# Attention scores issued one chunk earlier on the tensor engine, and the first head group's output evacuated earlier, in the three-step loop

A Trainium2 kernel in raw Bass, reviewed for correctness before it was run.

## The reference

~~~python
import numpy as np
import jax
import jax.numpy as jnp
def _softmax(x, axis=-1):
    return jax.nn.softmax(x, axis=axis)
def _gelu(x):
    return jax.nn.gelu(x, approximate=True)
def _silu(x):
    return jax.nn.silu(x)
def _sigmoid(x):
    return jax.nn.sigmoid(x)
def _layernorm(x, axis=-1, eps=1e-05):
    m = jnp.mean(x, axis=axis, keepdims=True)
    v = jnp.var(x, axis=axis, keepdims=True)
    return (x - m) / jnp.sqrt(v + eps)
def _scatter_add(tgt, idx, src, axis=0):
    return tgt.at[idx].add(src)
def _segment_sum(src, seg, n):
    return jax.ops.segment_sum(src, seg, n)
kernel_name = 'mk_adj_resnorm_d4_adj_r2_f75899'
def setup_inputs(seed: int=0):
    np.random.seed(seed)
    _w = jnp.asarray
    def _rec_inputs():
        import jax
        import jax.numpy as jnp
        _gk = jax.random.key(seed)
        x = 7.22e-05 + 1 * jax.random.normal(jax.random.fold_in(_gk, 1), (16, 512, 256), jnp.float32)
        _a = jax.random.bernoulli(jax.random.fold_in(_gk, 2), 0.03125, (512, 512))
        _af = _a.astype(jnp.float32)
        adj = _af
        return (x, adj)
    x, adj = _rec_inputs()
    def _L0_gnn_setup():
        import jax, jax.numpy as jnp
        import numpy as np
        B, N, D = (8, 1024, 256)
        key = jax.random.key(seed)
        k1, k2, k3, k4, k5 = jax.random.split(key, 5)
        neuron_states = jax.random.normal(k1, (B, N, D), dtype=jnp.float32)
        adjacency = jax.random.randint(k2, (N, N), 0, 2).astype(jnp.float32)
        scale = 1.0 / np.sqrt(D)
        Wq = jax.random.normal(k3, (D, D), dtype=jnp.float32) * scale
        Wk = jax.random.normal(k4, (D, D), dtype=jnp.float32) * scale
        Wv = jax.random.normal(k5, (D, D), dtype=jnp.float32) * scale
        return {'neuron_states': neuron_states, 'adjacency': adjacency, 'Wq': Wq, 'Wk': Wk, 'Wv': Wv}
    _L0_gnn_all = _L0_gnn_setup()
    _L0_gnn_in = {k: v for k, v in _L0_gnn_all.items() if k in ('Wq', 'Wk', 'Wv')}
    del _L0_gnn_all
    def _L1_gnn_setup():
        import jax, jax.numpy as jnp
        import numpy as np
        B, N, F_IN, F_OUT = (16, 1024, 256, 256)
        key = jax.random.key(seed)
        k1, k2, k3 = jax.random.split(key, 3)
        x = jax.random.normal(k1, (B, N, F_IN), dtype=jnp.float32)
        adj = jax.random.uniform(k2, (N, N), dtype=jnp.float32)
        bound = np.sqrt(6.0 / F_OUT)
        weight = jax.random.uniform(k3, (F_IN, F_OUT), dtype=jnp.float32, minval=-bound, maxval=bound)
        bias = jnp.zeros((F_OUT,), dtype=jnp.float32)
        return {'x': x, 'adj': adj, 'weight': weight, 'bias': bias}
    _L1_gnn_all = _L1_gnn_setup()
    _L1_gnn_in = {k: v for k, v in _L1_gnn_all.items() if k in ('weight', 'bias')}
    del _L1_gnn_all
    def _L2_gnn_setup():
        import jax, jax.numpy as jnp
        import numpy as np
        B, N, D, T = (64, 128, 256, 3)
        def _lin(v, W, b):
            return jnp.einsum('...i,oi->...o', v, W) + b
        key = jax.random.key(seed)
        ks = jax.random.split(key, 12)
        s2 = 1.0 / np.sqrt(2 * D)
        s1 = 1.0 / np.sqrt(D)
        return {'x': jax.random.normal(ks[0], (B, N, D), jnp.float32), 'in_mat': jax.random.uniform(ks[1], (N, N), jnp.float32) / N, 'out_mat': jax.random.uniform(ks[2], (N, N), jnp.float32) / N, 'w3_w': jax.random.normal(ks[3], (D, 2 * D), jnp.float32) * s2, 'w3_b': jnp.zeros((D,), jnp.float32), 'u3_w': jax.random.normal(ks[4], (D, D), jnp.float32) * s1, 'u3_b': jnp.zeros((D,), jnp.float32), 'w4_w': jax.random.normal(ks[5], (D, 2 * D), jnp.float32) * s2, 'w4_b': jnp.zeros((D,), jnp.float32), 'w5_w': jax.random.normal(ks[6], (D, 2 * D), jnp.float32) * s2, 'w5_b': jnp.zeros((D,), jnp.float32), 'u5_w': jax.random.normal(ks[7], (D, D), jnp.float32) * s1, 'u5_b': jnp.zeros((D,), jnp.float32)}
    _L2_gnn_all = _L2_gnn_setup()
    _L2_gnn_in = {k: v for k, v in _L2_gnn_all.items() if k in ('w3_w', 'w3_b', 'u3_w', 'u3_b', 'w4_w', 'w4_b', 'w5_w', 'w5_b', 'u5_w', 'u5_b')}
    del _L2_gnn_all
    def _L3_gnn_setup():
        import jax, jax.numpy as jnp
        import numpy as np
        B, N, D, H = (4, 1024, 256, 8)
        HD = D // H
        key = jax.random.key(seed)
        ks = jax.random.split(key, 10)
        x = jax.random.normal(ks[0], (B, N, D), dtype=jnp.float32)
        adj = (jax.random.uniform(ks[1], (N, N)) < 0.1).astype(jnp.float32)
        s = 1.0 / np.sqrt(D)
        Wq = jax.random.normal(ks[2], (D, D), dtype=jnp.float32) * s
        Wk = jax.random.normal(ks[3], (D, D), dtype=jnp.float32) * s
        Wv = jax.random.normal(ks[4], (D, D), dtype=jnp.float32) * s
        Wo = jax.random.normal(ks[5], (D, D), dtype=jnp.float32) * s
        bq = jnp.zeros((D,), jnp.float32)
        bk = jnp.zeros((D,), jnp.float32)
        bv = jnp.zeros((D,), jnp.float32)
        bo = jnp.zeros((D,), jnp.float32)
        return {'x': x, 'adj': adj, 'Wq': Wq, 'bq': bq, 'Wk': Wk, 'bk': bk, 'Wv': Wv, 'bv': bv, 'Wo': Wo, 'bo': bo}
    _L3_gnn_all = _L3_gnn_setup()
    _L3_gnn_in = {k: v for k, v in _L3_gnn_all.items() if k in ('Wq', 'bq', 'Wk', 'bk', 'Wv', 'bv', 'Wo', 'bo')}
    del _L3_gnn_all
    return {'x': x, 'adj': adj, 'L0_gnn_Wq': _L0_gnn_in['Wq'], 'L0_gnn_Wk': _L0_gnn_in['Wk'], 'L0_gnn_Wv': _L0_gnn_in['Wv'], 'L1_gnn_weight': _L1_gnn_in['weight'], 'L1_gnn_bias': _L1_gnn_in['bias'], 'L2_gnn_w3_w': _L2_gnn_in['w3_w'], 'L2_gnn_w3_b': _L2_gnn_in['w3_b'], 'L2_gnn_u3_w': _L2_gnn_in['u3_w'], 'L2_gnn_u3_b': _L2_gnn_in['u3_b'], 'L2_gnn_w4_w': _L2_gnn_in['w4_w'], 'L2_gnn_w4_b': _L2_gnn_in['w4_b'], 'L2_gnn_w5_w': _L2_gnn_in['w5_w'], 'L2_gnn_w5_b': _L2_gnn_in['w5_b'], 'L2_gnn_u5_w': _L2_gnn_in['u5_w'], 'L2_gnn_u5_b': _L2_gnn_in['u5_b'], 'L3_gnn_Wq': _L3_gnn_in['Wq'], 'L3_gnn_bq': _L3_gnn_in['bq'], 'L3_gnn_Wk': _L3_gnn_in['Wk'], 'L3_gnn_bk': _L3_gnn_in['bk'], 'L3_gnn_Wv': _L3_gnn_in['Wv'], 'L3_gnn_bv': _L3_gnn_in['bv'], 'L3_gnn_Wo': _L3_gnn_in['Wo'], 'L3_gnn_bo': _L3_gnn_in['bo']}
def reference(x, adj, L0_gnn_Wq, L0_gnn_Wk, L0_gnn_Wv, L1_gnn_weight, L1_gnn_bias, L2_gnn_w3_w, L2_gnn_w3_b, L2_gnn_u3_w, L2_gnn_u3_b, L2_gnn_w4_w, L2_gnn_w4_b, L2_gnn_w5_w, L2_gnn_w5_b, L2_gnn_u5_w, L2_gnn_u5_b, L3_gnn_Wq, L3_gnn_bq, L3_gnn_Wk, L3_gnn_bk, L3_gnn_Wv, L3_gnn_bv, L3_gnn_Wo, L3_gnn_bo):
    import jax
    import jax.numpy as jnp
    def _L0_gnn_ref(neuron_states, adjacency, Wq, Wk, Wv):
        import jax, jax.numpy as jnp
        import numpy as np
        B, N, D = (8, 1024, 256)
        q = jnp.einsum('bnd,ed->bne', neuron_states, Wq)
        k = jnp.einsum('bnd,ed->bne', neuron_states, Wk)
        v = jnp.einsum('bnd,ed->bne', neuron_states, Wv)
        rel = jnp.einsum('bnd,bmd->bnm', q, k)
        rel = adjacency.T[None, :, :] * rel
        rel = rel / jnp.linalg.norm(rel, axis=2, keepdims=True)
        return jnp.einsum('bnm,bmd->bnd', rel, v)
    def _L1_gnn_ref(x, adj, weight, bias):
        import jax, jax.numpy as jnp
        import numpy as np
        B, N, F_IN, F_OUT = (16, 1024, 256, 256)
        deg = adj.sum(axis=1)
        deg_inv_sqrt = jnp.where(deg > 0, jax.lax.rsqrt(deg), 0.0)
        norm_adj = adj * deg_inv_sqrt[:, None] * deg_inv_sqrt[None, :]
        support = jnp.einsum('bni,io->bno', x, weight)
        output = jnp.einsum('nm,bmo->bno', norm_adj, support)
        return output + bias
    def _L2_gnn_ref(x, in_mat, out_mat, w3_w, w3_b, u3_w, u3_b, w4_w, w4_b, w5_w, w5_b, u5_w, u5_b):
        import jax, jax.numpy as jnp
        import numpy as np
        B, N, D, T = (64, 128, 256, 3)
        def _lin(v, W, b):
            return jnp.einsum('...i,oi->...o', v, W) + b
        h = x
        for _ in range(T):
            a_in = jnp.einsum('nm,bmd->bnd', in_mat, h)
            a_out = jnp.einsum('nm,bmd->bnd', out_mat, h)
            av = jnp.concatenate([a_in, a_out], axis=-1)
            z = jax.nn.sigmoid(_lin(av, w3_w, w3_b) + _lin(h, u3_w, u3_b))
            r = jax.nn.sigmoid(_lin(av, w4_w, w4_b) + _lin(h, u3_w, u3_b))
            hv = jnp.tanh(_lin(av, w5_w, w5_b) + _lin(r * h, u5_w, u5_b))
            h = (1.0 - z) * h + z * hv
        return h
    def _L3_gnn_ref(x, adj, Wq, bq, Wk, bk, Wv, bv, Wo, bo):
        import jax, jax.numpy as jnp
        import numpy as np
        B, N, D, H = (4, 1024, 256, 8)
        HD = D // H
        b, n, d = x.shape
        q = (x @ Wq + bq).reshape(b, n, H, HD)
        k = (x @ Wk + bk).reshape(b, n, H, HD)
        v = (x @ Wv + bv).reshape(b, n, H, HD)
        scores = jnp.einsum('bqhd,bkhd->bhqk', q, k) / jnp.sqrt(jnp.float32(HD))
        scores = scores + (1.0 - adj)[None, None, :, :] * -1000000000.0
        attn = jax.nn.softmax(scores, axis=-1)
        out = jnp.einsum('bhqk,bkhd->bqhd', attn, v).reshape(b, n, d)
        return out @ Wo + bo
    x = _layernorm(x + _L0_gnn_ref(x, adj, L0_gnn_Wq, L0_gnn_Wk, L0_gnn_Wv), axis=-1)
    x = _layernorm(x + _L1_gnn_ref(x, adj, L1_gnn_weight, L1_gnn_bias), axis=-1)
    x = _layernorm(x + _L2_gnn_ref(x, adj, adj, L2_gnn_w3_w, L2_gnn_w3_b, L2_gnn_u3_w, L2_gnn_u3_b, L2_gnn_w4_w, L2_gnn_w4_b, L2_gnn_w5_w, L2_gnn_w5_b, L2_gnn_u5_w, L2_gnn_u5_b), axis=-1)
    x = _layernorm(x + _L3_gnn_ref(x, adj, L3_gnn_Wq, L3_gnn_bq, L3_gnn_Wk, L3_gnn_bk, L3_gnn_Wv, L3_gnn_bv, L3_gnn_Wo, L3_gnn_bo), axis=-1)
    return x
_drawn_inputs = setup_inputs
def setup_inputs(seed=0):
    import zlib
    import numpy as np
    out = dict(_drawn_inputs(seed))
    spreads = {'L1_gnn_bias': (0.0, 0.1),
     'L2_gnn_w3_b': (0.0, 0.1),
     'L2_gnn_u3_b': (0.0, 0.267),
     'L2_gnn_w4_b': (0.0, 2.0),
     'L2_gnn_w5_b': (0.0, 0.1),
     'L2_gnn_u5_b': (0.0, 0.1),
     'L3_gnn_bq': (0.0, 0.279),
     'L3_gnn_bk': (0.0, 2.0),
     'L3_gnn_bv': (0.0, 0.1),
     'L3_gnn_bo': (0.0, 0.1)}
    factors = {}
    for name, (base, spread) in spreads.items():
        noise = np.random.default_rng([zlib.crc32(name.encode()), seed]).standard_normal(out[name].shape)
        drawn = base * np.exp(spread * noise) if base else spread * noise
        out[name] = jnp.asarray(drawn.astype(out[name].dtype))
    for name, factor in factors.items():
        out[name] = (out[name] * factor).astype(out[name].dtype)
    return out
~~~

## The kernel before

This version passed the check below.

Parts that the change does not touch are left out, as marked.

~~~python
import numpy as np
from contextlib import ExitStack
import concourse.bass as bass
from concourse import mybir
F32 = mybir.dt.float32
F32R = mybir.dt.float32r
ALU = mybir.AluOpType
ACT = mybir.ActivationFunctionType
AX = mybir.AxisListType
P = 128
STEPS = 3
HEADS = 8
EPS = 1e-5
NEG = 1.0e9
def gnn_stack(nc, x, x_t, adj, wq0, wk0, wv0, w1, b1, w3, bw3, u3, bu3, w4, bw4, w5, bw5, u5, bu5,
              wq, bq, wk, bk, wv, bv, wo, bo, out):
    B, N, D = x.shape
    NT = N // P
    DT = D // P
    HD = D // HEADS
    UNIT = 2 * DT * N
    CHUNKS = 16
    TILES = 2 * CHUNKS
    RING = 10
    SLOTS = 6
# ... lines 26 to 29 left out
    with ExitStack() as ctx:
        def sb(name, shape, dt=F32):
            return ctx.enter_context(nc.sbuf_tensor(name, shape, dt))
        def sem(name):
            return ctx.enter_context(nc.semaphore(name))
# ... lines 35 to 38 left out
        W = {n: sb(f"W_{n}", [P, 2, DT, D], F32R) for n in wnames}
# ... lines 40 to 73 left out
        H, L = 0, 1
        XNS = rview(0, NT, D)
        HTS = rview(1, DT, N)
        AB0 = rview(2, DT, N)
        AB1 = rview(3, DT, N)
        UB, RELH, RELL = HTS, whole(3), whole(2)
        SRC = rview(4, 4, N, units=2)
        OT = rview(4, DT, N)
        STK = rview(6, 2, N, units=2)
        X3T = rview(7, DT, N)
        SC = fview(0, RING, N)
        X4 = fview(0, NT, D)
        LATER = RING * N
        REL = fview(LATER, NT, N)
        hT = fview(LATER, DT, N)
        tr = thv = fview(LATER + DT * N, DT, N)
        XS = fview(LATER + DT * N, NT, D)
        tz = fview(LATER + 2 * DT * N, DT, N)
        XIN = fview(LATER + 2 * DT * N, NT, D)
        XT = fview(LATER + 3 * DT * N, DT, N)
        xg, x3 = xn[:, 0], xn[:, 1]
        ps = ctx.enter_context(nc.psum_tensor("ps", [P, 8, N], F32))
        PT_BANK, O_BANK = 6, 7
        QK_BANK = (6, 7, 4, 5)
        CHAIN_G, CHAIN_T, CHAIN_O = 2 * 6 + 2 + 8 * STEPS, 4, 4
# ... lines 99 to 106 left out
        VIA_PSUM = ["g0", "wv0", "w4", "wd", "w5", "u3", "u5"]
        WT_BANK = [4, 5, 6, 7, 0, 1, 2]
        DIRECT = ["w1", "wk", "wv", "wo", "wq"]
        s_act = sem("setup_act"); s_dve = sem("setup_dve"); s_pe = sem("setup_pe"); s_pool = sem("setup_pool")
        NW, ND = len(VIA_PSUM), len(DIRECT)
# ... lines 112 to 307 left out
        def _(act):
# ... lines 309 to 327 left out
            def body(i, t, o):
# ... lines 329 to 336 left out
                def exponentials(k):
                    for s in (2 * k, 2 * k + 1):
                        act.wait_ge(ttr, t * TILES + (s + 1))
                        nc.scalar.activation(SC[:, s % RING], SC[:, s % RING], ACT.Exp, bias=nmax[:, s:s + 1],
                                             scale=-1.0, accum_out=esum[:, s:s + 1]).then_inc(ex, 1)
                def out_hi(b, gr):
                    act.wait_ge(pv, b * 4 + (2 * gr + 2))
                    copy(OT[:, H, gr], ps[:, O_BANK, :]).then_inc(ot_h, 1)
                def tiles_hi(dst, b, ready, signal):
                    for d in range(DT):
                        act.wait_ge(ready, i * 2 + (d + 1))
                        copy(dst[:, H, d], ps[:, b + d]).then_inc(signal, 1)
                def y_hi(d):
                    act.wait_ge(y_ps, i * 2 + (d + 1))
                    copy(AB0[:, H, d], ps[:, 2 + d]).then_inc(y_h, 1)
                def rel_hi(c):
                    act.wait_ge(rel_f, i * 2 + (c + 1))
                    copy(RELH[:, half(c)], REL[:, half(c)]).then_inc(rel_h, 1)
                if i is not None:
                    y_hi(0)
                if o is not None:
                    prob_copy(o, 15, 0)
                if i is not None:
                    y_hi(1)
                if o is not None:
                    prob_copy(o, 15, 1)
                if i is not None:
                    rel_hi(0)
                if o is not None:
                    out_hi(o, 1)
                if i is not None:
                    rel_hi(1)
                    act.wait_ge(rel_l, i * 2 + 2)
                    nc.scalar.activation(REL[:, :, :], REL[:, :, :], ACT.Square).then_inc(sq_f, 1)
                    tiles_hi(UB, 0, u_ps, u_h)
                if t is not None:
                    for d in range(DT):
                        act.wait_ge(x3_ps, t * 2 + (d + 1))
                        copy(X3T[:, H, d], ps[:, 4 + d]).then_inc(x3_h, 1)
                    for k in range(4):
                        act.wait_ge(qk_ps, t * 4 + (k + 1))
                        if isinstance(t, int) and t == 0:
                            act.wait_ge(s_dve, biases + 1)
                        nc.scalar.activation(SRC[:, k // 2, 2 * (k % 2)], ps[:, QK_BANK[k]], ACT.Identity,
                                             bias=cols[:, (BQ, BK)[k % 2], k // 2:k // 2 + 1]).then_inc(qk_h, 1)
                if i is not None:
                    for c in range(2):
                        act.wait_ge(x1s_f, i * 2 + (c + 1))
                        copy(XNS[:, H, half(c)], XS[:, half(c)]).then_inc(x1s_h, 1)
                    tiles_hi(AB0, 0, t_ps, t_h)
                if t is not None:
                    exponentials(0)
                    act.wait_ge(vv_ps, t + 1)
                    copy(vf[:, :, :], natural(6)).then_inc(vv_r, 1)
                    exponentials(1)
                if i is not None:
                    for c in range(2):
                        act.wait_ge(x2_r, i * 2 + (c + 1))
                        copy(XNS[:, H, half(c)], xg[:, half(c)]).then_inc(xn_h, 1)
                if t is not None:
                    prob_copy(t, 0, 0)
                    exponentials(2)
                    prob_copy(t, 0, 1)
                    prob_copy(t, 1, 0)
                if i is not None:
                    for d in range(DT):
                        act.wait_ge(hT_ps, i * 2 + (d + 1))
                        copy(hT[:, d], ps[:, 2 + d]).then_inc(h_c, 1)
                    for d in range(DT):
                        act.wait_ge(h_c, i * 2 + (d + 1))
                        copy(HTS[:, H, d], hT[:, d]).then_inc(hT_h, 1)
                if t is not None:
                    prob_copy(t, 1, 1)
                    exponentials(3)
                    prob_copy(t, 2, 0)
                for j in range(STEPS):
                    A, B_, C, E = [4 * (j + 1) + k for k in range(4)]
                    if i is not None:
                        m = i * 6 + 2 * j
                        for d in range(DT):
                            act.wait_ge(a_ps, m + (d + 1))
                            copy(AB0[:, H, d], ps[:, d]).then_inc(a_h, 1)
                    if t is not None:
                        if j == 0:
                            prob_copy(t, 2, 1)
                        prob_copy(t, A - 1, 0)
                        exponentials(A)
                    if i is not None:
                        for d in range(DT):
                            act.wait_ge(r_ps, m + (d + 1))
                            nc.scalar.activation(tr[:, d], ps[:, 2 + d], ACT.Tanh, bias=cols[:, BR, d:d + 1],
                                                 scale=0.5).then_inc(r_t, 1)
                    if t is not None:
                        prob_copy(t, A - 1, 1)
                        exponentials(B_)
                        prob_copy(t, A, 0)
                    if i is not None:
                        for d in range(DT):
                            act.wait_ge(z_ps, m + (d + 1))
                            nc.scalar.activation(tz[:, d], ps[:, 2 + d], ACT.Tanh, bias=cols[:, BZ, d:d + 1],
                                                 scale=0.5).then_inc(z_t, 1)
                    if t is not None:
                        prob_copy(t, A, 1)
                        if j == 2:
                            out_hi(t, 0)
                        exponentials(C)
                        prob_copy(t, B_, 0)
                    if i is not None:
                        for d in range(DT):
                            act.wait_ge(v_ps, m + (d + 1))
                            nc.scalar.activation(thv[:, d], ps[:, d], ACT.Tanh,
                                                 bias=cols[:, BH, d:d + 1]).then_inc(v_t, 1)
                    if t is not None:
                        prob_copy(t, B_, 1)
                        exponentials(E)
                    if i is not None:
                        if j < STEPS - 1:
                            for d in range(DT):
                                act.wait_ge(h_f, m + (d + 1))
                                copy(HTS[:, H, d], hT[:, d]).then_inc(hT_h, 1)
                            for c in range(2):
                                act.wait_ge(tp_ps, m + (c + 1))
                                copy(XNS[:, H, half(c)], natural(0)[:, half(c)]).then_inc(xn_h, 1)
                        else:
                            xT_hi(i + 1)
                    if t is not None:
                        prob_copy(t, C, 0)
                        prob_copy(t, C, 1)
            passes(act, body)
        @block.vector
        def _(dve):
            TT, STT, TS = nc.vector.tensor_tensor, nc.vector.scalar_tensor_tensor, nc.vector.tensor_scalar
            steps = [0]
            def prep(ins):
                steps[0] += 1
                ins.then_inc(c_set, 1)
            def settled():
                dve.wait_ge(c_set, steps[0])
            dve.wait_ge(adj_in, 16)
            prep(nc.vector.reduce_sum(dtmp[:, 0, :], adj_n[:, :, :], AX.X))
            settled()
            TS(dtmp[:, 1, :], dtmp[:, 0, :], 1.2e-38, None, ALU.max).then_inc(s_dve, 1)
            for s in range(NT):
                dve.wait_ge(s_act, adjT_h + s + 1)
                TT(adjT[:, L, s], ps[:, s, :], f32(adjT[:, H, s]), ALU.subtract).then_inc(s_dve, 1)
            dve.wait_ge(w2_in, 16 * 5)
            prep(TT(st4[:, :, 0:D], st4[:, :, 0:D], st4[:, :, D:2 * D], ALU.add))
            prep(TT(st3[:, :, 0:D], st3[:, :, 0:D], st3[:, :, D:2 * D], ALU.add))
            settled()
            dve.sem_inc(s_dve, 1)
            TT(st3[:, :, 0:D], st3[:, :, 0:D], st4[:, :, 0:D], ALU.subtract).then_inc(s_dve, 1)
            TT(st5[:, :, 0:D], st5[:, :, 0:D], st5[:, :, D:2 * D], ALU.add).then_inc(s_dve, 1)
            TS(stu5, stu5, 0.5, None, ALU.mult).then_inc(s_dve, 1)
            dve.wait_ge(s_pool, deg_r + 1)
            prep(TS(dtmp[:, 0, :], dtmp[:, 0, :], 0.0, None, ALU.is_gt))
            settled()
            prep(TT(dinv[:, :], dtmp[:, 0, :], dtmp[:, 2, :], ALU.mult))
            for k, name in enumerate(VIA_PSUM):
                dve.wait_ge(s_act, wt_h + k + 1)
                TT(W[name][:, L], ps[:, WT_BANK[k], :].rearrange("p (a b) -> p a b", a=DT), f32(W[name][:, H]),
                   ALU.subtract).then_inc(s_dve, 1)
            dve.wait_ge(s_act, lo_sum + 1)
            TS(inexact[:, 1:2], inexact[:, 0:1], 0.0, None, ALU.not_equal).then_inc(s_dve, 1)
            dve.wait_ge(s_pe, flag_ps + 1)
            nc.vector.tensor_copy(any_lo[:, :], ps[0:1, 4, 0:1]).then_inc(s_dve, 1)
            dve.wait_ge(w3_in, 16 * W3_LOADS)
            dve.wait_ge(s_pool, consts + 5)
            for d in range(DT):
                ins = TS(bvb[:, d, :], ident[:, :], 0.0, cols[:, BV, d:d + 1], ALU.mult, ALU.add)
            ins.then_inc(s_dve, 1)
            prep(TS(cols[:, BQ, :], cols[:, BQ, :], float(HD) ** -0.5, None, ALU.mult))
            prep(TT(cols[:, BZ, :], cols[:, BW3, :], cols[:, BU3, :], ALU.add))
            prep(TT(cols[:, BR, :], cols[:, BW4, :], cols[:, BU3, :], ALU.add))
            prep(TT(cols[:, BH, :], cols[:, BW5, :], cols[:, BU5, :], ALU.add))
            settled()
            prep(TS(cols[:, BZ, :], cols[:, BZ, :], 0.5, None, ALU.mult))
            prep(TS(cols[:, BR, :], cols[:, BR, :], 0.5, None, ALU.mult))
            settled()
            dve.wait_ge(s_pe, crow_ps + 1)
            TT(crow[:, :], crow[:, :], ps[:, 5, 0:D], ALU.add).then_inc(s_dve, 1)
            def body(i, t, o):
                first = isinstance(i, int) and i == 0
                count = {"g": 0, "t": 0, "o": 0}
                chains = {"g": (c_g, i, CHAIN_G), "t": (c_t, t, CHAIN_T), "o": (c_o, o, CHAIN_O)}
                def mark(which, ins):
                    count[which] += 1
# ... lines 523 to 554 left out
                def tile_lo(dst, b, d, ready, value, signal):
                    dve.wait_ge(ready, value)
                    TT(dst[:, L, d], ps[:, b + d], f32(dst[:, H, d]), ALU.subtract).then_inc(signal, 1)
                def out_lo(b, gr):
                    dve.wait_ge(ot_h, b * 2 + (gr + 1))
                    TT(OT[:, L, gr], ps[:, O_BANK, :], f32(OT[:, H, gr]), ALU.subtract).then_inc(ot_l, 1)
# ... lines 561 to 597 left out
                if o is not None:
                    out_lo(o, 1)
                if i is not None:
                    rel_of(1)
# ... lines 602 to 620 left out
                    n0, n1 = stats_of("o", X4, 3, 0), stats_of("o", X4, 3, 1)
                    n0, n1 = aggregate("o", 3, 0, n0), aggregate("o", 3, 1, n1)
                    variance("o", 3, 0, n0)
                    variance("o", 3, 1, n1)
                if i is not None:
                    dve.wait_ge(ssq_ps, i + 1)
                    nc.vector.tensor_copy(ssq[:, :], ps[:, 0, 0:NT]).then_inc(ssq_c, 1)
                if o is not None:
                    normalize(X4, X4, 3, 0, o)
                    normalize(X4, X4, 3, 1, o, x4_r)
                if i is not None:
                    dve.wait_ge(rn_r, i + 1)
                    if first:
                        dve.wait_ge(s_pool, wd_l + ND)
                    sums = []
                    for c in range(2):
                        dve.wait_ge(o_ps, i * 2 + (c + 1))
                        for s in (2 * c, 2 * c + 1):
                            ins = STT(xg[:, s], natural(2)[:, s], rnorm[:, s:s + 1], XIN[:, s], ALU.mult, ALU.add)
                        sums.append(mark("g", ins))
                    statistics("g", xg, 0, sums)
                def qk_lo(k):
                    dve.wait_ge(qk_h, t * 4 + (k + 1))
                    STT(SRC[:, k // 2, 2 * (k % 2) + L], ps[:, QK_BANK[k]], cols[:, (BQ, BK)[k % 2], k // 2:k // 2 + 1],
                        f32(SRC[:, k // 2, 2 * (k % 2)]), ALU.add, ALU.subtract).then_inc(qk_l, 1)
                if t is not None:
                    qk_lo(0)
                    qk_lo(1)
                if i is not None:
                    for c in range(2):
                        dve.wait_ge(ln_r[0], i * 2 + (c + 1))
                        n = mark("g", TT(rsd[:, half(c)], rstd[:, 0, half(c)], dinv[:, half(c)], ALU.mult))
                        after("g", n)
                        for s in (2 * c, 2 * c + 1):
                            ins = TS(XS[:, s], xg[:, s], mv[:, 0, s, 0:1], rsd[:, s:s + 1], ALU.subtract, ALU.mult)
                        ins.then_inc(x1s_f, 1)
                    for c in range(2):
                        dve.wait_ge(x1s_h, i * 2 + (c + 1))
                        TT(XNS[:, L, half(c)], XS[:, half(c)], f32(XNS[:, H, half(c)]), ALU.subtract).then_inc(x1s_l, 1)
                    normalize(xg, xg, 0, 0, i)
                    normalize(xg, xg, 0, 1, i, x1_r)
                if t is not None:
                    qk_lo(2)
                    qk_lo(3)
                if i is not None:
                    for d in range(DT):
                        tile_lo(AB0, 0, d, t_h, i * 2 + (d + 1), t_l)
                if t is not None:
                    masked(0)
                if i is not None:
                    dve.wait_ge(xb_r, i + 1)
                    sums = []
                    for c in range(2):
                        dve.wait_ge(o1_ps, i * 2 + (c + 1))
                        for s in (2 * c, 2 * c + 1):
                            ins = STT(xg[:, s], natural(2)[:, s], dinv[:, s:s + 1], xg[:, s], ALU.mult, ALU.add)
                        sums.append(mark("g", ins))
                    statistics("g", xg, 1, sums)
                if t is not None:
                    masked(1)
                if i is not None:
                    normalize(xg, xg, 1, 0, i, x2_r)
                    normalize(xg, xg, 1, 1, i, x2_r)
                    for c in range(2):
                        dve.wait_ge(xn_h, i * 6 + (c + 1))
                        TT(XNS[:, L, half(c)], xg[:, half(c)], f32(XNS[:, H, half(c)]), ALU.subtract).then_inc(xn_l, 1)
                if t is not None:
                    masked(2)
                    masked(3)
                if i is not None:
                    for d in range(DT):
                        dve.wait_ge(hT_h, i * 6 + (d + 1))
                        TT(HTS[:, L, d], hT[:, d], f32(HTS[:, H, d]), ALU.subtract).then_inc(hT_l, 1)
                for j in range(STEPS):
                    A, B_, C, E = [4 * (j + 1) + k for k in range(4)]
                    if i is not None:
                        m = i * 6 + 2 * j
                        for d in range(DT):
                            tile_lo(AB0, 0, d, a_h, m + (d + 1), a_l)
                    if t is not None:
                        masked(A)
                    if i is not None:
                        for d in range(DT):
                            dve.wait_ge(r_t, m + (d + 1))
                            after("g", mark("g", STT(tr[:, d], tr[:, d], 1.0, hT[:, d], ALU.add, ALU.mult)))
                            after("g", mark("g", nc.vector.tensor_copy(AB1[:, H, d], tr[:, d])))
                            TT(AB1[:, L, d], tr[:, d], f32(AB1[:, H, d]), ALU.subtract).then_inc(rh_l, 1)
                    if t is not None:
                        masked(B_)
                        if j == 2:
                            out_lo(t, 0)
                        masked(C)
                        masked(E)
                    if i is not None:
                        for d in range(DT):
                            dve.wait_ge(v_t, m + (d + 1))
                            after("g", mark("g", TT(thv[:, d], thv[:, d], hT[:, d], ALU.subtract)))
                            dve.wait_ge(z_t, m + (d + 1))
                            after("g", mark("g", STT(tz[:, d], tz[:, d], 1.0, thv[:, d], ALU.add, ALU.mult)))
                            STT(hT[:, d], tz[:, d], 0.5, hT[:, d], ALU.mult, ALU.add).then_inc(h_f, 1)
                        if j < STEPS - 1:
                            for d in range(DT):
                                dve.wait_ge(hT_h, m + (2 + d + 1))
                                TT(HTS[:, L, d], hT[:, d], f32(HTS[:, H, d]), ALU.subtract).then_inc(hT_l, 1)
                            for c in range(2):
                                dve.wait_ge(xn_h, m + (2 + c + 1))
                                TT(XNS[:, L, half(c)], natural(0)[:, half(c)], f32(XNS[:, H, half(c)]),
                                   ALU.subtract).then_inc(xn_l, 1)
                for which, (s, b, per) in chains.items():
                    assert b is None or count[which] == per, (which, count[which])
            passes(dve, body)
        @block.tensor
        def _(pe):
            mm = nc.tensor.matmul
            def mm3(dst, w_h, w_l, m_h, m_l, first, last, again=False):
                mm(dst, w_h, m_h, start=first, stop=False, skip_group_check=again)
                mm(dst, w_l, m_h, start=False, stop=False, skip_group_check=again)
                return mm(dst, w_h, m_l, start=False, stop=last, skip_group_check=again)
            def block_of(b, w, src, q, d, first, last, again=False):
                c = slice(q * P, (q + 1) * P)
                return mm3(ps[:, b + q, :], w[:, H, d, c], w[:, L, d, c], src[:, H, d], src[:, L, d],
                           first, last, again)
            def natural_tiles(b, src, w, c, signal):
                for s in (2 * c, 2 * c + 1):
                    cols_s = slice(s * P, (s + 1) * P)
                    for d in range(DT):
                        ins = mm3(natural(b)[:, s], src[:, H, d, cols_s], src[:, L, d, cols_s], w[:, H, d], w[:, L, d],
                                  d == 0, d == DT - 1)
                if signal is not None:
                    ins.then_inc(signal, 1)
                return ins
            def gather(xs, ready, value, signal):
                for c in range(2):
                    pe.wait_ge(ready, value + c)
                    for q in range(DT):
                        if c == 0 and q == 1:
                            pe.wait_ge(ready, value + 1)
                        for s in (2 * c, 2 * c + 1):
                            part = slice(q * P, (q + 1) * P)
                            mm(ps[:, q, :], xs[:, H, s, part], adjT[:, H, s], start=s == 0, stop=False)
                            if s < NT - 1:
                                mm(ps[:, q, :], xs[:, L, s, part], adjT[:, H, s], start=False, stop=False)
                with pe.If(lo_words > 0):
                    for q in range(DT):
                        for s in range(NT):
                            mm(ps[:, q, :], xs[:, H, s, q * P:(q + 1) * P], adjT[:, L, s], start=False, stop=False)
                for q in range(DT):
                    mm(ps[:, q, :], xs[:, L, NT - 1, q * P:(q + 1) * P], adjT[:, H, NT - 1],
                       start=False, stop=True).then_inc(signal, 1)
            pe.wait_ge(s_pool, consts + 5)
            pe.wait_ge(adj_in, 16)
            for s in range(NT):
                for r in range(NT):
                    ins = nc.tensor.transpose(ps[:, s, r * P:(r + 1) * P], adj_n[:, r, s * P:(s + 1) * P],
                                              ident[:, :])
                ins.then_inc(s_pe, 1)
            pe.wait_ge(w0_in, 16 * 3)
            for d in range(DT):
                for e in range(DT):
                    ins = mm(ps[:, WT_BANK[0], d * D:(d + 1) * D], stq0[:, e, d * P:(d + 1) * P], stk0[:, e, :],
                             start=e == 0, stop=e == DT - 1)
            ins.then_inc(s_pe, 1)
            for k, src in enumerate((stv0, st4, st3, st5, stu3, stu5), 1):
                if k >= 2:
                    pe.wait_ge(s_dve, w2_sum + min(k - 1, 4))
                if k >= 4:
                    pe.wait_ge(s_dve, adjT_l + k - 3)
                for d in range(DT):
                    for q in range(DT):
                        ins = nc.tensor.transpose(ps[:, WT_BANK[k], d * D + q * P:d * D + (q + 1) * P],
                                                  src[:, q, d * P:(d + 1) * P], ident[:, :])
                ins.then_inc(s_pe, 1)
# ... lines 793 to 801 left out
            def body(i, t, o):
                first = isinstance(i, int) and i == 0
                def score(k):
                    slot = k % 4
                    if k % 4 == slot and k % 8 < 4:
# ... lines 807 to 881 left out
                        if s % 2 == 0:
                            pe.wait_ge(rel_l, i * 2 + (s // 2 + 1))
                        for q in range(DT):
                            c = slice(q * P, (q + 1) * P)
                            ins = mm3(ps[:, q, :], XNS[:, H, s, c], XNS[:, L, s, c], RELH[:, s], RELL[:, s],
                                      s == 0, s == NT - 1)
                            if s == NT - 1:
                                ins.then_inc(u_ps, 1)
                if t is not None:
                    if o is not None:
                        pe.wait_ge(x4a, o + 1)
                    pe.wait_ge(x3_r, t + 1)
                    for d in range(DT):
                        for s in range(NT):
                            ins = nc.tensor.transpose(ps[:, 4 + d, s * P:(s + 1) * P], x3[:, s, d * P:(d + 1) * P],
                                                      ident[:, :])
                        ins.then_inc(x3_ps, 1)
                if i is not None:
                    pe.wait_ge(u_l, i * 2 + 2)
                    natural_tiles(2, UB, W["wv0"], 0, o_ps)
                    pe.wait_ge(sq_s, i * (NT - 1) + (NT - 1))
                    for s in range(NT):
                        ins = mm(ps[:, 0, s:s + 1], REL[:, 0, s * P:(s + 1) * P], ones1[:, :], start=True, stop=True)
                    ins.then_inc(ssq_ps, 1)
                    natural_tiles(2, UB, W["wv0"], 1, o_ps)
                if t is not None:
                    pe.wait_ge(x3_l, t * 2 + 2)
                    if isinstance(t, int) and t == 0:
                        pe.wait_ge(s_pool, wd_l + ND)
                    for k in range(4):
                        w, c = W[("wq", "wk")[k % 2]], slice(k // 2 * P, (k // 2 + 1) * P)
                        for d in range(DT):
                            ins = mm3(ps[:, QK_BANK[k], :], w[:, H, d, c], w[:, L, d, c], X3T[:, H, d], X3T[:, L, d],
                                      d == 0, d == DT - 1)
                        ins.then_inc(qk_ps, 1)
                if i is not None:
                    pe.wait_ge(ssq_c, i + 1)
                    gather(XNS, x1s_l, i * 2 + 1, t_ps)
                if t is not None:
                    score(0)
                if i is not None:
                    if first:
                        pe.wait_ge(s_pool, wd_l + ND)
                    pe.wait_ge(t_l, i * 2 + 2)
                    natural_tiles(2, AB0, W["w1"], 0, o1_ps)
                    natural_tiles(2, AB0, W["w1"], 1, o1_ps)
                if t is not None:
                    score(1)
                    pe.wait_ge(qk_l, t * 4 + 2)
                    natural_tiles(6, X3T, W["wv"], 0, None)
                    natural_tiles(6, X3T, W["wv"], 1, vv_ps)
                    score(2)
                    back(t, 0, 0)
                    score(3)
                    back(t, 0, 1)
                    back(t, 1, 0)
                    back(t, 1, 1)
                if i is not None:
                    for s in range(NT):
                        if s % 2 == 0:
                            pe.wait_ge(x2_r, i * 2 + (s // 2 + 1))
                        for d in range(DT):
                            ins = nc.tensor.transpose(ps[:, 2 + d, s * P:(s + 1) * P], xg[:, s, d * P:(d + 1) * P],
                                                      ident[:, :])
                            if s == NT - 1:
                                ins.then_inc(hT_ps, 1)
                if t is not None:
                    back(t, 2, 0)
                def u3_of(j):
                    if j > 0:
                        pe.wait_ge(z_t, i * 6 + 2 * j)
                    for d in range(DT):
                        pe.wait_ge(hT_l, i * 6 + (2 * j + d + 1))
                        for q in range(DT):
                            block_of(2, W["u3"], HTS, q, d, d == 0, False)
                for j in range(STEPS):
                    A, B_, C, E = [4 * (j + 1) + k for k in range(4)]
                    if i is not None:
                        m = i * 6 + 2 * j
                        if j > 0:
                            u3_of(j)
                    if i is not None:
                        gather(XNS, xn_l, m + 1, a_ps)
                    if t is not None:
                        if j == 0:
                            back(t, 2, 1)
                        back(t, A - 1, 0)
                        score(A)
                    if i is not None:
                        if j == 0:
                            u3_of(j)
                        for d in range(DT):
                            pe.wait_ge(a_l, m + (d + 1))
                            for q in range(DT):
                                ins = block_of(2, W["w4"], AB0, q, d, False, d == DT - 1)
                                if d == DT - 1:
                                    ins.then_inc(r_ps, 1)
                    if t is not None:
                        back(t, A - 1, 1)
                        score(B_)
                    if i is not None:
                        pe.wait_ge(a_l, m + 2)
                        for d in range(DT):
                            for q in range(DT):
                                block_of(0, W["w5"], AB0, q, d, d == 0, False)
                    if t is not None:
                        back(t, A, 0)
                        score(C)
                    if i is not None:
                        for q in range(DT):
                            pe.wait_ge(r_t, m + (q + 1))
                            for d in range(DT):
                                ins = block_of(2, W["wd"], AB0, q, d, False, d == DT - 1, True)
                            ins.then_inc(z_ps, 1)
                    if t is not None:
                        back(t, A, 1)
                        score(E)
                    for d in range(DT):
                        if i is not None:
                            pe.wait_ge(rh_l, m + (d + 1))
                            for q in range(DT):
                                ins = block_of(0, W["u5"], AB1, q, d, False, d == DT - 1)
                                if d == DT - 1:
                                    ins.then_inc(v_ps, 1)
                        if t is not None:
                            back(t, B_, d)
                    if t is not None:
                        values(t, j)
                    if i is not None:
                        pe.wait_ge(v_t, m + 2)
                    for d in range(DT):
                        if i is not None:
                            pe.wait_ge(h_f, m + (d + 1))
                            for s in range(NT):
                                ins = nc.tensor.transpose(natural(0)[:, s, d * P:(d + 1) * P],
                                                          hT[:, d, s * P:(s + 1) * P], ident[:, :])
                                if d == DT - 1 and s % 2 == 1:
                                    ins.then_inc(tp_ps, 1)
                        if t is not None:
                            back(t, C, d)
            passes(pe, body)
_INS = ["x", "x_T", "adj", "L0_gnn_Wq", "L0_gnn_Wk", "L0_gnn_Wv", "L1_gnn_weight", "L1_gnn_bias",
        "L2_gnn_w3_w", "L2_gnn_w3_b", "L2_gnn_u3_w", "L2_gnn_u3_b", "L2_gnn_w4_w", "L2_gnn_w4_b",
        "L2_gnn_w5_w", "L2_gnn_w5_b", "L2_gnn_u5_w", "L2_gnn_u5_b",
        "L3_gnn_Wq", "L3_gnn_bq", "L3_gnn_Wk", "L3_gnn_bk", "L3_gnn_Wv", "L3_gnn_bv", "L3_gnn_Wo", "L3_gnn_bo"]
def kernel(**inputs):
    import concourse.bacc as bacc
    from concourse.bass_utils import run_bass_kernel_spmd
    nc = bacc.Bacc("TRN2", target_bir_lowering=False, num_devices=1, dynamic_dma_scratch_size=2048)
    laid = {"x_T": np.asarray(inputs["x"]).transpose(0, 2, 1)}
    arrays, args = {}, []
    for name in _INS:
        a = np.ascontiguousarray(laid.get(name, inputs.get(name)))
        arrays[f"in_{name}"] = a
        args.append(nc.dram_tensor(f"in_{name}", a.shape, mybir.dt.from_np(a.dtype), kind="ExternalInput").ap())
    shape = tuple(inputs["x"].shape)
    args.append(nc.dram_tensor("out_0", shape, F32, kind="ExternalOutput").ap())
    gnn_stack(nc, *args)
    r = run_bass_kernel_spmd(nc, [arrays], core_ids=[0])
    return r.results[0]["out_0"]
~~~

## The change

The attention part of one batch runs interleaved with the gated graph steps of the next. The change lets the tensor engine issue each chunk's score matmuls one position earlier in the step loop, so that the vector engine finds scores waiting when it reaches `masked`. It also moves `out_hi(t, 0)` and `out_lo(t, 0)` forward in the last step, so that the output bank is emptied well before `values(t, 2)` needs it. The set of instructions, their operands and every semaphore target stay as they were.

~~~diff
--- before.py
+++ after.py
@@ -419,8 +419,10 @@
                     if t is not None:
                         if j == 0:
                             prob_copy(t, 2, 1)
                         prob_copy(t, A - 1, 0)
+                        if j == 2:
+                            out_hi(t, 0)
                         exponentials(A)
                     if i is not None:
                         for d in range(DT):
                             act.wait_ge(r_ps, m + (d + 1))
@@ -436,10 +438,8 @@
                             nc.scalar.activation(tz[:, d], ps[:, 2 + d], ACT.Tanh, bias=cols[:, BZ, d:d + 1],
                                                  scale=0.5).then_inc(z_t, 1)
                     if t is not None:
                         prob_copy(t, A, 1)
-                        if j == 2:
-                            out_hi(t, 0)
                         exponentials(C)
                         prob_copy(t, B_, 0)
                     if i is not None:
                         for d in range(DT):
@@ -698,18 +698,18 @@
                         for d in range(DT):
                             tile_lo(AB0, 0, d, a_h, m + (d + 1), a_l)
                     if t is not None:
                         masked(A)
+                        if j == 2:
+                            out_lo(t, 0)
                     if i is not None:
                         for d in range(DT):
                             dve.wait_ge(r_t, m + (d + 1))
                             after("g", mark("g", STT(tr[:, d], tr[:, d], 1.0, hT[:, d], ALU.add, ALU.mult)))
                             after("g", mark("g", nc.vector.tensor_copy(AB1[:, H, d], tr[:, d])))
                             TT(AB1[:, L, d], tr[:, d], f32(AB1[:, H, d]), ALU.subtract).then_inc(rh_l, 1)
                     if t is not None:
                         masked(B_)
-                        if j == 2:
-                            out_lo(t, 0)
                         masked(C)
                         masked(E)
                     if i is not None:
                         for d in range(DT):
@@ -959,15 +959,17 @@
                     if i is not None:
                         m = i * 6 + 2 * j
                         if j > 0:
                             u3_of(j)
+                    if t is not None:
+                        score(A)
                     if i is not None:
                         gather(XNS, xn_l, m + 1, a_ps)
                     if t is not None:
                         if j == 0:
                             back(t, 2, 1)
                         back(t, A - 1, 0)
-                        score(A)
+                        score(B_)
                     if i is not None:
                         if j == 0:
                             u3_of(j)
                         for d in range(DT):
@@ -977,26 +979,25 @@
                                 if d == DT - 1:
                                     ins.then_inc(r_ps, 1)
                     if t is not None:
                         back(t, A - 1, 1)
-                        score(B_)
+                        score(C)
                     if i is not None:
                         pe.wait_ge(a_l, m + 2)
                         for d in range(DT):
                             for q in range(DT):
                                 block_of(0, W["w5"], AB0, q, d, d == 0, False)
                     if t is not None:
                         back(t, A, 0)
-                        score(C)
+                        score(E)
                     if i is not None:
                         for q in range(DT):
                             pe.wait_ge(r_t, m + (q + 1))
                             for d in range(DT):
                                 ins = block_of(2, W["wd"], AB0, q, d, False, d == DT - 1, True)
                             ins.then_inc(z_ps, 1)
                     if t is not None:
                         back(t, A, 1)
-                        score(E)
                     for d in range(DT):
                         if i is not None:
                             pe.wait_ge(rh_l, m + (d + 1))
                             for q in range(DT):
~~~

## The check

The check is the build for the chip, then a run in the instruction-level simulator with its race detector on. The run must end, and the outputs must be finite and agree with the reference within bounds. The ways it can end:

A. it passes
B. a data race: two accesses to the same memory (SBUF, PSUM or DRAM) that nothing orders, a PSUM bank conflict among them
C. a semaphore race: a wait that different increments can meet, or an increment or clear that is not ordered with a wait and can change what the wait sees
D. deadlock or hang: instructions wait on each other for ever, whether the build finds the cycle, the simulator stops, or the run times out
E. NaN or inf turns up in an output or on the way
F. wrong values: finite, but they differ from the reference by more than the check allows
G. a read of memory that was never written or still holds another tile's data, or an access out of bounds
H. the build refuses the kernel: no space, an operand or instruction that the hardware rules do not allow, or a check of the builder such as low-precision accumulation
I. the chip stops the program with an error

## The review, before the run

The bodies of `score`, `back`, `values` and `masked`, and the DMA queues, are not shown. What follows uses their call order and the visible waits.

**1. Deadlock from the earlier scores (main risk).** The g path uses banks 0–3, and `PT_BANK, O_BANK = 6, 7`. That leaves banks 4 and 5 for a chunk's two tiles, so `score(k)` must wait for `masked(k-1)`. The old order already needed an explicit wait: `score(C)` followed only `back(t, A, 0)`, which says nothing about `masked(B_)`. The new blocking points are:
- `score(A)` before `gather` needs `masked(A-1)`. In DVE order that is the previous step's `masked(E)`, or `masked(3)` for j=0. The former precedes the `xn_l` work that `gather` awaits; `masked(3)` follows it, but needs nothing from `gather`.
- `score(B_)` needs `masked(A)`, which follows `tile_lo` on `a_h`. ACT's copies of `a_ps` need only `gather`, already issued.
- `score(C)` needs `masked(B_)`, which sits behind the `r_t` loop. `r_ps` is issued before `score(C)`. ACT reaches that tanh after `prob_copy(t, A - 1, 0)` and `exponentials(A)`, both satisfiable by then.
- `score(E)` needs `masked(C)`, which directly follows `masked(B_)` on DVE. It does not need `z_t` or `v_t`, so placing `wd` after `score(E)` closes no cycle.

**2. SC ring.** `RING = 10` is five chunks, so `masked(k)` needs `back(k-5)`. In one step the needs are A-5, A-4, A-3 and A-2. `back(A-2)` is the previous step's `back(t, C, d)`. For j=0 it is chunk 2, whose second half is issued before `score(B_)`. All are issued before the PE can block on the matching `masked`.

**3. Probability bank.** `back` and `prob_copy` keep their order. ACT does `prob_copy(A-1,0)`, r tanh, `prob_copy(A-1,1)`, `prob_copy(A,0)`, z tanh, `prob_copy(A,1)`. Each matching PE producer comes early enough. `SLOTS = 6` is unaffected because `values` has not moved.

**4. Output bank.** `out_hi` waits `pv >= t*4 + 2`, reached at `values(t, 1)` at the end of j=1. The new place is in j=2, after `prob_copy(t, 11, 0)`. `back(11,0)` needs nothing from `out_lo`, so ACT cannot stall for ever. `out_lo` waits on `ot_h` before reading bank 7, so ACT and DVE do not read it together; the Trainium skill's PSUM page counts even two reads of one bank and quadrant as a collision. PE next writes bank 7 in `values(t, 2)`. `score(15)` precedes that and waits for `masked(14)`, which follows `out_lo` in DVE order, now with more slack.

**5. OT over SRC.** `OT = rview(4, DT, N)` shares unit 4 with `SRC[:, 0]`, the first head group's q and k. Its stack loads finish before scores 0–3. `values(t, 1)` comes later on PE and raises `pv`, so the earlier OT write is ordered behind those DMA reads. Group 1 lies in unit 5, untouched.

**6. STK reload.** `slot = k % 4` with `k % 8 < 4` suggests that chunks 8–11 wait for reloaded slots, last read by chunks 4–7. `score(8)` now precedes `gather` and `back(7,0)` of j=1. A reload released by score, mask or exponential progress is safe. A DMA queue that first waits on something produced after that gather would hang. This is the place of least trust, because the queue is hidden; the natural order gives no reason for such a wait.

**7. Open accumulation groups.** For j > 0 `score(A)` runs while the u3 groups in banks 2 and 3 are open, and `score(E)` while the w5 groups in banks 0 and 1 are open. A start flag acts only within its own bank, so banks 4 and 5 cannot disturb them.

**8. Counts and boundary passes.** Chunks A, B_, C and E are each scored once per step, 4–15 over j=0..2. `out_hi(t, 0)` and `out_lo(t, 0)` still run once. `out_lo` calls no `mark`, so the chain assertion holds. The moved calls stay under `t is not None`. With `i` absent, the remaining attention order has no cycle.

Shapes, dtypes, initialisation and arithmetic are unchanged.

A 85%, B 4%, C 1%, D 7%, E 0%, F 1%, G 1%, H 1%, I 0%
Forecast: A.

## The result

The version passed the check. It also gave the right result on a Trainium2 chip.

## An earlier try

An earlier version of this change deadlocked:

~~~text
DeadlockException: Deadlock detected!
simulate(): machine quiescent with 44 timeline(s) still parked — deadlock:
  core 0 I-1215: parked on SemWait { wait: SyncWait { sync_type: semaphore, id: 161, ant_name: Some("z_ps"), wait_mode: sem_ge_imm, wait_value: Some(11), wait_reg: None }, receive_overhead_ns: 8 }
  core 0 I-1217: parked on DeviceAcquire { device: Engine { engine: Activation, component: WAIT_STAGE }, role: OTHER, parts: DeviceParts { mask: 65535, mode: 0 } }
  core 0 I-1219: parked on DeviceAcquire { device: Engine { engine: Activation, component: WAIT_STAGE }, role: OTHER, parts: DeviceParts { mask: 65535, mode: 0 } }
  core 0 I-135: parked on SemWait { wait: SyncWait { sync_type: semaphore, id: 166, ant_name: Some("h_ready"), wait_mode: sem_ge_imm, wait_value: Some(12), wait_reg: None }, receive_overhead_ns: 0 }
  core 0 I-2434: parked on SemWait { wait: SyncWait { sync_type: semaphore, id: 191, ant_name: Some("ot_h"), wait_mode: sem_ge_imm, wait_value: Some(1), wait_reg: None }, receive_overhead_ns: 7 }
  core 0 I-2436: parked on DeviceAcquire { device: Engine { engine: DVE, component: WAIT_STAGE }, role: OTHER, parts: DeviceParts { mask: 65535, mode: 0 } }
[cut]
~~~

From that version to this one:

~~~diff
--- before.py
+++ after.py
@@ -414,37 +414,37 @@
                     if i is not None:
                         m = i * 6 + 2 * j
                         for d in range(DT):
                             act.wait_ge(a_ps, m + (d + 1))
                             copy(AB0[:, H, d], ps[:, d]).then_inc(a_h, 1)
                     if t is not None:
                         if j == 0:
                             prob_copy(t, 2, 1)
                         prob_copy(t, A - 1, 0)
+                        if j == 2:
+                            out_hi(t, 0)
                         exponentials(A)
                     if i is not None:
                         for d in range(DT):
                             act.wait_ge(r_ps, m + (d + 1))
                             nc.scalar.activation(tr[:, d], ps[:, 2 + d], ACT.Tanh, bias=cols[:, BR, d:d + 1],
                                                  scale=0.5).then_inc(r_t, 1)
                     if t is not None:
                         prob_copy(t, A - 1, 1)
                         exponentials(B_)
                         prob_copy(t, A, 0)
                     if i is not None:
                         for d in range(DT):
                             act.wait_ge(z_ps, m + (d + 1))
                             nc.scalar.activation(tz[:, d], ps[:, 2 + d], ACT.Tanh, bias=cols[:, BZ, d:d + 1],
                                                  scale=0.5).then_inc(z_t, 1)
                     if t is not None:
                         prob_copy(t, A, 1)
-                        if j == 2:
-                            out_hi(t, 0)
                         exponentials(C)
                         prob_copy(t, B_, 0)
                     if i is not None:
                         for d in range(DT):
                             act.wait_ge(v_ps, m + (d + 1))
                             nc.scalar.activation(thv[:, d], ps[:, d], ACT.Tanh,
                                                  bias=cols[:, BH, d:d + 1]).then_inc(v_t, 1)
                     if t is not None:
                         prob_copy(t, B_, 1)
@@ -693,28 +693,28 @@
                         TT(HTS[:, L, d], hT[:, d], f32(HTS[:, H, d]), ALU.subtract).then_inc(hT_l, 1)
                 for j in range(STEPS):
                     A, B_, C, E = [4 * (j + 1) + k for k in range(4)]
                     if i is not None:
                         m = i * 6 + 2 * j
                         for d in range(DT):
                             tile_lo(AB0, 0, d, a_h, m + (d + 1), a_l)
                     if t is not None:
                         masked(A)
+                        if j == 2:
+                            out_lo(t, 0)
                     if i is not None:
                         for d in range(DT):
                             dve.wait_ge(r_t, m + (d + 1))
                             after("g", mark("g", STT(tr[:, d], tr[:, d], 1.0, hT[:, d], ALU.add, ALU.mult)))
                             after("g", mark("g", nc.vector.tensor_copy(AB1[:, H, d], tr[:, d])))
                             TT(AB1[:, L, d], tr[:, d], f32(AB1[:, H, d]), ALU.subtract).then_inc(rh_l, 1)
                     if t is not None:
                         masked(B_)
-                        if j == 2:
-                            out_lo(t, 0)
                         masked(C)
                         masked(E)
                     if i is not None:
                         for d in range(DT):
                             dve.wait_ge(v_t, m + (d + 1))
                             after("g", mark("g", TT(thv[:, d], thv[:, d], hT[:, d], ALU.subtract)))
                             dve.wait_ge(z_t, m + (d + 1))
                             after("g", mark("g", STT(tz[:, d], tz[:, d], 1.0, thv[:, d], ALU.add, ALU.mult)))
                             STT(hT[:, d], tz[:, d], 0.5, hT[:, d], ALU.mult, ALU.add).then_inc(h_f, 1)
~~~

## Which parts matter

Each of these was run through the same check:

- the change without its part at lines 423 to 423 (from `exponentials(A)`) of the kernel before: deadlocked ("DeadlockException: Deadlock detected! / simulate(): machine quiescent with 45 timeline(s) still parked — deadlock: /   core 0 I-1208: parked on DeviceAcquire { device: Engine { engine: Activation, component: WAIT_STAGE }, role: OTHER, parts: DeviceParts { mask: 65535, mode: 0 } }")
- the change without its part at lines 440 to 702 (from `if j == 2:`) of the kernel before: deadlocked ("DeadlockException: Deadlock detected! / simulate(): machine quiescent with 42 timeline(s) still parked — deadlock: /   core 0 I-1246: parked on SemWait { wait: SyncWait { sync_type: semaphore, id: 190, ant_name: Some("pv_done"), wait_mode: sem_ge_imm, wait_value: Some(3), wait_reg: None }, receive_overhead_ns: 4 }")
- the change without its part at lines 710 to 711 (from `if j == 2:`) of the kernel before: failed with a data race ("RaceCondition: Single-core race (core 0) / WRITE(ra) without proper synchronization with prior op READ(ra) which is PE instruction #1145, but this WRITE is only synchronized with PE instructions through #1127. / Prior Instruction I-4780 :  PE Matmult out=[dt.float32@ps_set+2048:[[4096, 128], [1, 256]]] in=[dt.float32r@W_wo_set+768:[[1024, 128], [1, 256]], dt.float32r@ra_set+8704:[[16384, 128], [1, 128]]] start_tensor_calc=False stop_tensor_calc=True tile_size=(128, 128) tile_position=(0, 0) ")

## Why

**The cycle.** The earlier try had the new tensor-engine order but left `out_hi(t, 0)` and `out_lo(t, 0)` in their old places. Its parked waits give the trip. `z_ps >= 11` equals `i * 6 + 2 * j + 1` for i=1, j=2, and `ot_h >= 1` equals `b * 2 + (gr + 1)` for b=0, gr=0. So A, B_, C, E are 12, 13, 14, 15. In code order:

- ACT: `prob_copy(t, A, 0)`, the z tanh on `z_ps` (parked), `prob_copy(t, A, 1)`, then `out_hi(t, 0)`.
- DVE: `masked(B_)`, `out_lo(t, 0)` on `ot_h` (parked), then `masked(C)`.
- PE: `back(t, A, 0)`, `score(E)`, then the `wd` blocks that raise `z_ps`.

`out_lo` waits for `out_hi`, which is behind the z tanh. The z tanh waits for `wd`, which is behind `score(E)`. If `score(15)` needs `masked(14)`, that sits behind `out_lo`, and the ring closes. This last link is inferred: the body of `score` and PE's parked line are not printed. It is the only candidate if `prob_copy(t, 12, 0)` waits for `back(t, 12, 0)`, because only `score(E)` and an already satisfied `r_t` wait then precede the first `z_ps` increment. In the kernel before, `wd` came before `score(E)`, so the old places were harmless.

**Why it holds now.** `out_hi(t, 0)` follows `prob_copy(t, A - 1, 0)`. Ahead of it in this trip, as far as the printed lines and the names of the hidden helpers show, ACT needs `gather` for the `a_ps` copies and `back(t, 11, 0)`, both of which PE issues before `score(B_)`; the call itself waits for `pv >= t * 4 + 2`, which by the call order comes from `values(t, 1)` in the trip before. `out_lo` follows `masked(A)`, so `score(B_)` does not depend on it. `score(C)` does: `masked(B_)` is behind both `out_lo` and the `r_t` loop. Both are released by PE work issued before `score(C)`: `back(t, 11, 0)` for `out_hi`, the `w4` blocks for `r_ps`. `score(E)` then needs nothing from `z_ps`.

By this order, the earlier `out_hi` breaks the ring. Moving only `out_lo` would leave one, since `masked(13)` and so `score(14)` would hang on an `out_hi` behind `z_ps`. Moving only `out_hi` looks free of a cycle. Neither was run.

**The runs with a part left out** test missing or doubled work, not the order alone.

- Without line 423, `out_hi(t, 0)` vanishes from both places, so its `ot_h` increment is missing and the program deadlocks.
- Without 440 to 702, `out_hi(t, 0)` runs twice and `out_lo(t, 0)` never. Something waits for `pv_done >= 3`, which fits `values(t, 2)` held back for an output bank that was never released; that wait is in lines left out.
- Without 710 to 711, `out_lo(t, 0)` runs twice and `ot_l` rises three times per batch. The racing read at `ra_set+8704` is `OT[:, H, 1]` (unit 4 starts at 8192, plus 512). A projection waiting for a count of two could start before `out_hi(o, 1)` writes that tile, which fits an unordered later WRITE. The writer is not named, and `qk_lo(0)` writes the same bytes, so this is inference.

**Other orders.** `out_lo` waits on `ot_h`, so ACT and DVE do not read bank 7 together for one group. The moved scores passed with the race detector on, but their own waits and the `STK` reload queue are not printed, so which line orders them is not settled.

## On a chip

This version also gave the right result on a Trainium2 chip, so nothing is known to be open. How often it ran there is not shown; the Trainium skill's PSUM page says engines that meet on one bank and quadrant can return wrong data, near the edge of the overlap even without an error, which depends on real timing.

## The review in hindsight

The forecast was right. The step that decided it was the one for `score(E)`: "It does not need `z_t` or `v_t`, so placing `wd` after `score(E)` closes no cycle." In j=2 that holds because `out_hi(t, 0)` no longer stands behind the z tanh, so the `ot_h` that `out_lo(t, 0)` waits for does not hang on `z_ps`.

The gap is that the review does not say that the new score order requires the evacuation move. Section 4 treats the evacuation move as "now with more slack", and the intent explains it as emptying the bank well before `values(t, 2)`. The earlier try shows that, with the new score order, the old places deadlock. Section 1 also says that `masked(B_)` "sits behind the `r_t` loop" and leaves out that in j=2 it sits behind `out_lo` too, hence behind ACT's `out_hi`. The pieces that close that link are in section 4, where ACT is shown not to stall, so the conclusion stands. Listing, for the old places under the new score order, every wait before each `masked` call in j=2 and what stands ahead of its releaser would have shown why the move was required.

## What to carry to other kernels

When work is issued earlier on one engine, list for each moved item everything that stands ahead of its releaser on the other engines, including calls guarded to a single trip such as `if j == 2:`. A rare copy between two regular steps can close a cycle in that trip alone, as in the earlier try. When a call is moved, check that it leaves the old place and appears in the new one exactly once: one copy missing starved a wait here, and one too many came with a data race.
